# Windowed spectral mixing with a local convolution branch and scaled residual

A Trainium2 kernel in raw Bass, and a series of changes to it. Each change is traced through the code, then its result is given.

Earlier blocks build the DFT tables `G`, gather statistics and write a local convolution branch to `local_scratch`. The last block walks every batch in rows of `PS` image lines: in row k the tensor engine runs sixteen `s1` products, six query-key blocks and three `s2_v` blocks, and `PLAN` interleaves steps for row k-1 (`kl`) and the final products of row k-2 (`kf`). The scalar and vector engines follow the same block order with `PLAN_ACT` and `PLAN_DVE`, the Pool engine scales the residual, and the sync engine issues the loads and stores. Banks 0 to 3 rotate among the `s1`, query-key and v products, while banks 4 to 7 serve the inverse DFT, centering, variance, transposes and final products. Counting semaphores order the engines; most start at 1, which `after` adds to its count, while `v_act` starts at 2.

## The inputs

The reference program's inputs, by name, type and shape:

~~~text
x: float32 [4, 64, 512, 512]
L0_conv_w: float32 [1, 1, 3]
L1_conv_dl1_w1: float32 [16, 16]
L1_conv_dl1_b1: float32 [16]
L1_conv_dl1_w2: float32 [144, 16]
L1_conv_dl1_b2: float32 [144]
L1_conv_dl2_w1: float32 [16, 16]
L1_conv_dl2_b1: float32 [16]
L1_conv_dl2_w2: float32 [400, 16]
L1_conv_dl2_b2: float32 [400]
L1_conv_fs_hid_w: float32 [144, 48]
L1_conv_fs_hid_b: float32 [144]
L1_conv_fs_dw_w: float32 [144, 3, 3]
L1_conv_fs_dw_b: float32 [144]
L1_conv_fs_ln_w: float32 [48]
L1_conv_fs_ln_b: float32 [48]
L1_conv_fs_out_w: float32 [48, 48]
L1_conv_fs_out_b: float32 [48]
L1_conv_last_w: float32 [64, 64]
L1_conv_last_b: float32 [64]
~~~

## The kernel

This version passes the check below. Parts that the changes do not touch are left out, as marked.

~~~python
from contextlib import ExitStack
import numpy as np
import concourse.bass as bass
from concourse import mybir
F32 = mybir.dt.float32
F16 = mybir.dt.float16
ALU = mybir.AluOpType
ACT = mybir.ActivationFunctionType
AX = mybir.AxisListType.X
C = 64
NL = 16
NF = C - NL
PS = 8
WIN = PS + 2
NWIN = WIN * WIN
PX = PS * PS
NSPEC = 128
NG = 2 * NSPEC + PX
HID_SCALE = 64.0
SPEC_SCALE = 8.0
LO = 64
SETK = 9 + 25 + 2
LB_ROWS = 122
EPS_GN = 1e-5
EPS_LN = 1e-6
QKB = 8
VB = 16
# ... lines 28 to 41 left out
def dft_tables():
    rows = spectral_rows()
    y, x = np.meshgrid(np.arange(PS), np.arange(PS), indexing="ij")
    E = np.zeros((10, NG, NWIN + 1))
# ... lines 46 to 100 left out
def program(nc, t):
    x, out, scratch = t["x"], t["out"], t["local_scratch"]
    B, _, H, W = x.shape
    HW = H * W
    HH = H // 2
    NPR = H // PS
    PW = W // PS
    NPAIR = PW // 2
    SR = 8
    NST = HH // SR
    NCH = NPAIR // 8
    NS1 = PW // 4
    NQK, NV = NF // QKB, NF // VB
    HWID = W // 2
    NRG = PS * HWID // 512
    RPG = PS // NRG
    BANDS = bands(H)
    NB = len(BANDS)
    assert W == 512 and NPAIR % 8 == 0 and NST % 2 == 0 and NS1 == 16 and NRG == 4
    ctx = ExitStack()
    with ctx:
        def sb(name, shape, dt=F32):
            return ctx.enter_context(nc.sbuf_tensor(name, shape, dt))
        def sem(name):
            return ctx.enter_context(nc.semaphore(name))
        banks = ctx.enter_context(nc.psum_tensor("banks", [128, 8, 512], F32))
        K = {n: sb(n, list(t[n].shape)) for n in ("center", "chan_avg", "identity", "inverse")}
# ... lines 128 to 141 left out
        G = [sb(f"G_{part}", [NWIN + 1, NF, NG], F16) for part in ("hi", "lo")]
# ... lines 143 to 152 left out
        K["diagonals"] = early.enter_context(nc.sbuf_tensor("diagonals", [128, 138], F32))
        local_k = early.enter_context(nc.sbuf_tensor("local_k", [128, B * NL + 1, SETK], F32))
        with ExitStack() as st:
            for n in ("pair_avg", "quad_avg", "from_prev", "from_next", "pick_half0", "pick_half1",
                      "pick_freq", "pick_out", "side0", "side1", "ones_row", "w_scale", "bias_scale", "spread"):
                K[n] = st.enter_context(nc.sbuf_tensor(n, list(t[n].shape), F32))
            def sb1(name, shape):
                return st.enter_context(nc.sbuf_tensor(name, shape, F32))
            def sem1(name):
                return st.enter_context(nc.semaphore(name))
# ... lines 163 to 168 left out
            V = {n: sb1(f"c_{n}", [128, B]) for n in (
                "mean", "var", "mc", "d", "e", "vc", "M", "d1", "e1", "v1", "i1", "r", "s", "t1", "t2",
                "g", "rg", "a", "m2", "a2", "v2", "bb", "d2", "e2", "v3", "i2", "r2", "A", "B", "bm", "Am")}
            BS = sb1("BS", [128, 10, B])
            H0 = sb1("H0", [NL, 8, B])
            H1 = sb1("H1", [NL, 8, B])
            CS = sb1("CS", [NL, 2, B])
            TOT = sb1("TOT", [NL, B])
            hid = [sb1(f"hid{n}", [NL, B]) for n in (1, 2)]
            ST = sb1("ST", [NL, B, 9])
            PR = sb1("PR", [NL, B, 9])
            KB = sb1("KB", [NL, B, SETK])
            pooled2 = sb1("pooled2", [NL, B])
            pooled2s = sb1("pooled2s", [NL, B])
            AB = sb1("AB", [NF + 1, 2, B])
# ... lines 184 to 199 left out
            NCONST = [0]
            x_halves = x.rearrange("b c (h r) w -> b (c h) (r w)", h=2)
            with nc.Block() as block:
                @block.sync
                def _(sp):
                    def load(dst, src):
                        sp.dma_start(dst, src).then_inc(s_const, 16)
                        NCONST[0] += 16
                    for n in K:
                        load(K[n][:, :], t[n][:, :])
                    load(gate_w[:, :], t["gate_w"][:, :])
                    for n in (0, 1):
                        load(w1T[n][:, :], t[f"mlp{n + 1}_w1T"][:, :])
                        load(b1[n][:, :], t[f"mlp{n + 1}_b1"][:, :])
                        load(w2T[n][:, :, :], t[f"mlp{n + 1}_w2T"][:, :, :])
                        load(b2[n][:, :], t[f"mlp{n + 1}_b2"][:, :])
                    load(hid_wb[:, :], t["hid_wb"][:, :])
                    load(dw_wb[:, :], t["dw_wb"][:, :])
                    load(ln_w[:, :], t["ln_w"][:, :])
                    load(ln_b[:, :], t["ln_b"][:, :])
                    for s in range(2):
                        load(out_w2[:, s, :], t["out_w"][:, :])
                        load(last_wT[:, s, :], t["last_wT"][NL:C, :])
                    load(out_b[:, :], t["out_b"][:, :])
                    load(last_b[:, :], t["last_b"][:, :])
                    sp.wait_ge(s_set, 1)
                    for s in range(2):
                        load(final_w[2 * NF + NL * s:2 * NF + NL * (s + 1), s, :], t["last_wT"][0:NL, :])
                    for b in range(B):
                        for h in range(2):
                            sp.dma_start(edge[h:128:2, b, :], x[b, :, h * (H - 1), :]).then_inc(edge_in, 16)
                    for n in range(NG // 32):
                        if n:
                            sp.wait_ge(table_mm, n)
                        sp.dma_start(ebuf[:, :], t["dft"][n]).then_inc(table_in, 16)
                    with sp.Fori(0, B) as b:
                        with sp.Fori(0, NST // 2) as n2:
                            for par in range(2):
                                sp.wait_ge(stat_done, b * NST + n2 * 2 + par + 1)
                                sp.sem_inc(sp_passed, 1)
                                sp.dma_start(xs[:, par, :], x_halves[b, :, bass.ds((n2 * 2 + par) * SR * W, SR * W)]
                                             ).then_inc(x_in[par], 16)
                @block.gpsimd
                def _(pool):
                    nc.gpsimd.memset(final_w[:, :, :], 0.0).then_inc(s_set, 1)
                    nc.gpsimd.memset(eps_gn[:, :], EPS_GN).then_inc(s_set, 1)
                    nc.gpsimd.memset(eps_ln[:, :], EPS_LN).then_inc(s_set, 1)
                    nc.gpsimd.memset(ones49[:, :], 1.0).then_inc(s_set, 1)
                    nc.gpsimd.memset(local_k[:, B * NL, :], 0.0).then_inc(s_set, 1)
                    for part in hid_m:
                        nc.gpsimd.memset(part[:, :, :], 0.0).then_inc(s_set, 1)
# ... lines 251 to 321 left out
                def _(act):
                    act.wait_ge(s_const, NCONST[0])
                    for n in range(NG // 32):
                        act.wait_ge(table_mm, n + 1)
                        for j in range(4):
                            nc.scalar.copy(G[0][:, :, 32 * n + 8 * j:32 * n + 8 * (j + 1)].rearrange("p c f -> p f c"),
                                           banks[0:NWIN + 1, j, 0:8 * NF].rearrange("p (f c) -> p f c", c=NF)
                                           ).then_inc(table_hi, 1)
                    act.wait_ge(s_set, 4)
                    act.wait_ge(prep_dve, 5)
                    nc.scalar.activation(V["r"][:, :], V["i1"][:, :], ACT.Sqrt).then_inc(prep_act, 1)
                    nc.scalar.activation(V["g"][:, :], V["t2"][:, :], ACT.Sigmoid).then_inc(prep_act, 1)
                    act.wait_ge(prep_dve, 8)
                    nc.scalar.activation(V["r2"][:, :], V["i2"][:, :], ACT.Sqrt).then_inc(prep_act, 1)
                    act.wait_ge(prep_pe, 8)
                    nc.scalar.activation(hid[0][:, :], banks[0:NL, 6, 0:B], ACT.Relu, bias=b1[0][:, :]
                                         ).then_inc(prep_act, 1)
                    act.wait_ge(prep_pe, 10)
                    nc.scalar.activation(hid[1][:, :], banks[0:NL, 7, 0:B], ACT.Relu, bias=b1[1][:, :]
                                         ).then_inc(prep_act, 1)
                @block.vector
                def _(dve):
# ... lines 344 to 366 left out
                    with dve.Fori(0, B) as b:
                        with dve.Fori(0, NST // 2) as n2:
                            for par in range(2):
                                n = n2 * 2 + par
                                dve.wait_ge(x_in[par], 16 * (b * (NST // 2) + n2) + 16)
                                for r in range(SR):
                                    v.bn_stats(stats[:, b, n * SR + r, :], xs[:, par, r * W:(r + 1) * W])
# ... lines 374 to 381 left out
                    def tt(o, a, c, op):
                        return v.tensor_tensor(V[o][:, :], V[a][:, :], V[c][:, :], op)
# ... lines 384 to 422 left out
                    dve.wait_ge(prep_act, 3)
                    link(tt("A", "a", "r2", ALU.mult))
                    link(tt("B", "bm", "r2", ALU.mult))
                    dve.wait_ge(edge_in, 32 * B)
                    v.tensor_reduce(BS[:, 0, :], edge[:, :, :], AX, ALU.add)
# ... lines 428 to 491 left out
        with ExitStack() as st:
            def sb3(name, shape):
                return st.enter_context(nc.sbuf_tensor(name, shape, F32))
            def sem3(name):
                return st.enter_context(nc.semaphore(name))
# ... lines 497 to 513 left out
            NSTEP = 2 * NB
            LAG = min(4, NSTEP)
            with nc.Block() as block:
                def cells():
                    return [(n, n // NB, n % NB) for n in range(NSTEP)]
                def store_local(sp, k, n, b, c2):
                    ch, bd = n // NB, n % NB
                    r0, r1 = BANDS[bd][0]
                    sp.wait_ge(l_y2, k * NSTEP + n + 3)
                    sp.sem_inc(sp_passed, 1)
                    sp.dma_start(scratch[b, c2 * 2 + ch, r0:r1, :], y2[0:r1 - r0, n % 2, :]
                                 ).then_inc(l_st[n % 2], 16)
                @block.sync
                def _(sp):
                    sp.sem_inc(l_st[0], 1)
                    sp.sem_inc(l_st[1], 1)
                    with sp.Fori(0, B) as b:
                        with sp.Fori(0, NL // 2) as c2:
                            k = b * (NL // 2) + c2
                            for n, ch, bd in cells():
                                z0, z1 = BANDS[bd][2]
                                sp.wait_ge(l_z, k * NSTEP + n + 1)
                                sp.sem_inc(sp_passed, 1)
                                sp.dma_start(xl[0:z1 - z0, n % 2, :], x[b, c2 * 2 + ch, z0:z1, :]
                                             ).then_inc(l_in[n % 2], 16)
                                if n >= LAG:
                                    store_local(sp, k, n - LAG, b, c2)
                            for n in range(NSTEP - LAG, NSTEP):
                                store_local(sp, k, n, b, c2)
                    for n in (0, 1):
                        sp.wait_ge(l_st[n], 1 + 16 * (B * NL // 2) * NB)
# ... lines 545 to 550 left out
                def _(act):
                    act.sem_inc(l_z, 2)
                    act.sem_inc(l_y1, 2)
                    act.wait_ge(l_set, 2)
                    with act.Fori(0, B) as b:
                        with act.Fori(0, NL // 2) as c2:
                            k = b * (NL // 2) + c2
                            for n, ch, bd in cells():
                                z0, z1 = BANDS[bd][2]
                                act.wait_ge(l_in[n % 2], 16 * (k * NB + n // 2 + 1))
                                act.wait_ge(l_p1, k * NSTEP + n + 1)
                                act.wait_ge(l_T, 2 * k + ch + 1)
                                nc.scalar.activation(zl[0:z1 - z0, n % 2, 1:W + 1], xl[0:z1 - z0, n % 2, :],
                                                     ACT.Identity, bias=taps[0:z1 - z0, ch, 35:36],
                                                     scale=taps[0:z1 - z0, ch, 34:35]).then_inc(l_z, 1)
                                if n >= 1:
                                    y1_out(act, k, n - 1)
                            y1_out(act, k, NSTEP - 1)
                @block.tensor
                def _(pe):
                    pe.sem_inc(l_p1, 2)
                    pe.sem_inc(l_p2, 2)
                    pe.wait_ge(l_set, 2)
                    def three(k, n):
                        ch, bd = n // NB, n % NB
                        (r0, r1), (a0, a1), (z0, z1) = BANDS[bd]
                        pe.wait_ge(l_z, k * NSTEP + n + 3)
                        pe.wait_ge(l_y1, k * NSTEP + n + 1)
                        off = a0 - z0
                        for dx in range(3):
                            last = nc.tensor.matmul(banks[0:a1 - a0, n % 2, :],
                                                    T3[0:z1 - z0, ch, dx, off:off + a1 - a0],
                                                    zl[0:z1 - z0, n % 2, dx:dx + W], start=dx == 0, stop=dx == 2)
                        last.then_inc(l_p1, 1)
                    def five(k, n):
                        ch, bd = n // NB, n % NB
                        (r0, r1), (a0, a1), (z0, z1) = BANDS[bd]
                        pe.wait_ge(l_y1, k * NSTEP + n + 3)
                        pe.wait_ge(l_y2, k * NSTEP + n + 1)
                        off = r0 - a0
                        for dx in range(5):
                            last = nc.tensor.matmul(banks[0:r1 - r0, 2 + n % 2, :],
                                                    T5[0:a1 - a0, ch, dx, off:off + r1 - r0],
                                                    y1[0:a1 - a0, n % 2, dx:dx + W], start=dx == 0, stop=dx == 4)
                        last.then_inc(l_p2, 1)
                    with pe.Fori(0, B) as b:
                        with pe.Fori(0, NL // 2) as c2:
                            k = b * (NL // 2) + c2
                            for n in range(NSTEP):
                                if n % NB == 0:
                                    pe.wait_ge(l_T, 2 * k + n // NB + 1)
                                three(k, n)
                                if n:
                                    five(k, n - 1)
                            five(k, NSTEP - 1)
                @block.vector
                def _(dve):
                    v = nc.vector
                    for n in (0, 1):
                        v.memset(zl[:, n, :], 0.0)
                        last = v.memset(y1[:, n, :], 0.0)
                    last.then_inc(l_set, 2)
                    dve.sem_inc(l_y2, 2)
                    dve.sem_inc(l_chain, 1)
                    def matrices(cell, ch):
                        base = cell * 34 + 1
                        v.tensor_copy(taps[:, ch, :], local_k[:, bass.ds(cell, 1), :]
                                      .rearrange("p a q -> p (a q)")).then_inc(l_chain, 1)
                        dve.wait_ge(l_chain, base + 1)
                        n = 1
                        for T, side, first in ((T3, 3, 0), (T5, 5, 9)):
                            for ky in range(side):
                                if ky:
                                    dve.wait_ge(l_chain, base + n)
                                for dx in range(side):
                                    s = 3 + ky - side // 2
                                    tap = taps[:, ch, first + ky * side + dx:first + ky * side + dx + 1]
                                    diagonal = K["diagonals"][:, s:s + 132]
                                    if ky == 0:
                                        i = v.tensor_scalar(T[:, ch, dx, :], diagonal, tap, None, ALU.mult)
                                    else:
                                        i = v.scalar_tensor_tensor(T[:, ch, dx, :], diagonal, tap, T[:, ch, dx, :],
                                                                   ALU.mult, ALU.add)
                                    n += 1
                                    i.then_inc(l_T if n == 35 else l_chain, 1)
                                if n in (10, 20, 30):
                                    yield
                    def y2_out(k, n):
                        r0, r1 = BANDS[n % NB][0]
                        dve.wait_ge(l_p2, k * NSTEP + n + 3)
                        dve.wait_ge(l_st[n % 2], 16 * (k * NB + n // 2) + 1)
                        v.tensor_copy(y2[0:r1 - r0, n % 2, :], banks[0:r1 - r0, 2 + n % 2, :]).then_inc(l_y2, 1)
                    for _part in matrices(0, 0):
                        pass
                    with dve.Fori(0, B * NL // 2) as k:
                        for ch in range(2):
                            parts = matrices(2 * k + ch + 1, 1 - ch)
                            for n in range(ch * NB, (ch + 1) * NB):
                                next(parts, None)
                                if n == (ch + 1) * NB - 1:
                                    for _part in parts:
                                        pass
                                y2_out(k, n)
# ... lines 654 to 676 left out
        cur_set = sem("batch_coefficients_set")
        wins_hi = sem("windows_high_parts")
        wins_lo = sem("windows_low_parts")
        s1_mm = sem("s1_products")
        s1_act = sem("hidden_high_parts")
        s1_dve = sem("hidden_low_parts")
        qk_mm = sem("qk_products")
        qk_act = sem("k_spectra_copied")
        qk_dve = sem("spectral_products")
        v_mm = sem("v_products")
        v_act = sem("v_copied")
        o_mm = sem("inverse_dft")
        o_act = sem("inverse_dft_copied")
        oc_mm = sem("centered")
        sq_act = sem("squared")
        var_mm = sem("variance")
        ln_act = sem("variance_log")
        r_act = sem("rstd_ready")
        vt_mm = sem("v_transposed")
        t_dve = sem("normed_ready")
        y_dve = sem("mixed_ready")
        fin_mm = sem("final_products")
        fin_dve = sem("final_sums")
        xr_in = sem("residual_x_in")
        y2_in = sem("local_branch_in")
        xa_done = sem("residual_scaled")
        stored = sem("output_stored")
        BO, BOC, BVAR, BVT = 4, 5, 6, 7
        BCEN = (BOC, BO)
        BFIN = (BVAR, BVT)
        def after(eng, s, count):
            eng.wait_ge(s, count + 1)
        BLOCKS = [f"s{m}" for m in range(NS1)] + [f"q{q}" for q in range(NQK)] + [f"v{r}" for r in range(NV)]
        PLAN = {"s1": ["o0"], "s2": ["f0"], "s4": ["o1"], "s5": ["f1"], "s7": ["o2"], "s8": ["f2"],
                "s10": ["o3"], "s11": ["f3"], "s13": ["c0"], "s15": ["c1", "r0", "t0"],
                "q1": ["r1"], "q2": ["c2", "t1"], "q3": ["r2", "c3"], "q4": ["r3", "t2"], "q5": ["t3"]}
        PLAN_ACT = {"s1": ["o0"], "s4": ["o1"], "s7": ["o2"], "s10": ["o3"], "s13": ["c0"], "s15": ["c1", "r0"],
                    "q1": ["r1", "w0"], "q2": ["c2", "w1"], "q3": ["r2", "c3"], "q4": ["r3"],
                    "q5": ["w2"], "v0": ["w3"]}
        PLAN_DVE = {"s2": ["f0"], "s5": ["f1"], "s8": ["f2"], "s11": ["f3"],
                    "q0": ["n0"], "q1": ["n1"], "q2": ["w0"], "q3": ["w1", "n2"], "q4": ["n3"], "q5": ["w2"],
                    "v0": ["w3"]}
        def rows_of_batch(eng, b, row):
            k0 = b * NPR
            row(k0, None, None, True)
            row(k0 + 1, k0, None, True)
            with eng.Fori(2, NPR - 1) as j:
                row(k0 + j, k0 + j - 1, k0 + j - 2, True)
            row(k0 + (NPR - 1), k0 + (NPR - 2), k0 + (NPR - 3), False)
            row(None, k0 + (NPR - 1), k0 + (NPR - 2), False)
            row(None, None, k0 + (NPR - 1), False)
        def run_row(plan, main, steps, k, kl, kf, following):
            for block in BLOCKS:
                if k is not None:
                    main[block[0]](k, int(block[1:]))
                for step in plan.get(block, ()):
                    kind, n = step[0], int(step[1:])
# ... lines 734 to 741 left out
        def window_part(i):
            return i * (W // 4), (i + 1) * (W // 4) + (2 if i == 3 else 0)
        def s1_slot(m):
            return (m + 1) % 2 * 2
        with nc.Block() as block:
            @block.gpsimd
            def _(pool):
                nc.gpsimd.memset(band[:, :, :], 1.0).then_inc(m_set, 1)
                nc.gpsimd.memset(hidden[0][:, :, :], 1.0).then_inc(m_set, 1)
                nc.gpsimd.memset(hidden[1][:, :, :], 0.0).then_inc(m_set, 1)
                nc.gpsimd.memset(wins[:, :], 0.0).then_inc(m_set, 1)
                nc.gpsimd.memset(osb[:, :, :], 0.0).then_inc(m_set, 1)
                nc.gpsimd.memset(sq[:, :, :], 0.0).then_inc(m_set, 1)
                pool.wait_ge(m_set, 6)
                nc.gpsimd.memset(band[:, :, 0:1], 0.0).then_inc(m_set, 1)
                nc.gpsimd.memset(band[:, :, W + 1:W + 2], 0.0).then_inc(m_set, 1)
                pool.sem_inc(xa_done, 1)
                with pool.Fori(0, B) as b:
                    pool.wait_ge(cur_set, b + 1)
                    pool.sem_inc(pool_passed, 1)
                    with pool.Fori(0, NPR) as j:
                        k = b * NPR + j
                        after(pool, xr_in, 32 * (k + 1))
                        pool.sem_inc(pool_passed, 1)
                        nc.gpsimd.tensor_scalar(xa[:, :, :], xa[:, :, :], a_cur[:, :], c_cur[:, :],
                                                ALU.mult, ALU.add).then_inc(xa_done, 1)
            @block.sync
            def _(sp):
                for s in (xr_in, y2_in, stored):
                    sp.sem_inc(s, 1)
                sp.sem_inc(band_in, 1)
                sp.wait_ge(m_set, 8)
                def load_band(b, k, j, y0, n, at):
                    sp.dma_start(band[0:NF, at:at + n, 1:W + 1], x[b, NL:C, bass.ds(y0, n), :]
                                 ).then_inc(band_in, 16)
                def set_row(r, source):
                    if source == "zeros":
                        sp.dma_start(band[:, r, 1:W + 1], t["zeros"][:, :]).then_inc(edge_rows_in, 16)
                    else:
                        sp.dma_start(band[NF:NF + 1, r, 1:W + 1], t["ones"][:, :]).then_inc(edge_rows_in, 16)
                def load_rest(b, k, j):
                    after(sp, fin_dve, 4 * k)
                    sp.sem_inc(sp_passed, 1)
                    after(sp, fin_mm, 4 * k)
                    sp.sem_inc(sp_passed, 1)
                    for s in range(2):
                        sp.dma_start(xa[C * s:C * (s + 1), :, :],
                                     x[b, :, bass.ds(j * PS, PS), HWID * s:HWID * (s + 1)]).then_inc(xr_in, 16)
                        p = 2 * NF + NL * s
                        sp.dma_start(mixed[p:p + NL, :, :],
                                     scratch[b, :, bass.ds(j * PS, PS), HWID * s:HWID * (s + 1)]).then_inc(y2_in, 16)
                def store(b, k, j):
                    after(sp, fin_dve, 4 * (k + 1))
                    sp.sem_inc(sp_passed, 1)
                    for s in range(2):
                        sp.dma_start(out[b, :, bass.ds(j * PS, PS), HWID * s:HWID * (s + 1)],
                                     ot[C * s:C * (s + 1), :, :]).then_inc(stored, 16)
                def band_free(k):
                    after(sp, wins_lo, 4 * k)
                    sp.sem_inc(sp_passed, 1)
                with sp.Fori(0, B) as b:
                    k0 = b * NPR
                    band_free(k0)
                    set_row(0, "zeros")
                    set_row(WIN - 1, "ones")
                    sp.wait_ge(edge_rows_in, 64 * b + 32)
                    load_band(b, k0, 0, 0, PS + 1, 1)
                    band_free(k0 + 1)
                    set_row(0, "ones")
                    sp.wait_ge(edge_rows_in, 64 * b + 48)
                    load_band(b, k0 + 1, 1, PS - 1, WIN, 0)
                    band_free(k0 + 2)
                    load_band(b, k0 + 2, 2, 2 * PS - 1, WIN, 0)
                    load_rest(b, k0, 0)
                    band_free(k0 + 3)
                    load_band(b, k0 + 3, 3, 3 * PS - 1, WIN, 0)
                    with sp.Fori(4, NPR - 1) as j:
                        band_free(k0 + j)
                        load_band(b, k0 + j, j, j * PS - 1, WIN, 0)
                        store(b, k0 + j - 4, j - 4)
                        load_rest(b, k0 + j - 3, j - 3)
                    j = NPR - 1
                    band_free(k0 + j)
                    set_row(WIN - 1, "zeros")
                    sp.wait_ge(edge_rows_in, 64 * b + 64)
                    load_band(b, k0 + j, j, j * PS - 1, WIN - 1, 0)
                    for j in range(NPR - 4, NPR):
                        store(b, k0 + j - 1, j - 1)
                        load_rest(b, k0 + j, j)
                    store(b, k0 + NPR - 1, NPR - 1)
                sp.wait_ge(stored, 32 * B * NPR + 1)
            @block.tensor
            def _(pe):
                for s in (s1_mm, qk_mm, v_mm, o_mm, oc_mm, var_mm, vt_mm, fin_mm):
                    pe.sem_inc(s, 1)
                pe.wait_ge(m_set, 8)
                def s1(k, m):
                    if m == 1:
                        pe.wait_ge(v_act, 3 * k + 2)
                    elif m >= 2:
                        after(pe, s1_dve, 16 * k + m - 1)
                    after(pe, wins_lo, 4 * k + min(m // 4 + 1 + (m % 4 == 3), 4))
                    if m == 0:
                        pe.wait_ge(v_act, 3 * k - 1 + 2)
                    for i in range(4):
                        x0 = (4 * m + i) * PS
                        for part in range(2):
                            last = nc.tensor.matmul(banks[:, s1_slot(m) + i // 2, i % 2 * 3 * NF:(i % 2 + 1) * 3 * NF],
                                                    wins[:, x0 * WIN:x0 * WIN + 128], hid_cur[part][:, :],
                                                    start=part == 0, stop=part == 1)
                    last.then_inc(s1_mm, 1)
                def split_product(to, ch, columns, o):
                    for n, (g, h) in enumerate(((0, 1), (0, 0), (1, 0))):
                        last = nc.tensor.matmul(to, G[g][:, ch, columns], hidden[h][:, o, :], start=n == 0, stop=n == 2)
                    return last
                def s2_qk(k, q):
                    if q == 0:
                        after(pe, s1_dve, 16 * k + 16)
                    elif q >= 2:
                        after(pe, qk_dve, 6 * k + q - 1)
                    for part in range(2):
                        for c in range(QKB):
                            ch = q * QKB + c
                            last = split_product(banks[:, q % 2 * 2 + part, c * PW:(c + 1) * PW], ch,
                                                 slice(part * NSPEC, (part + 1) * NSPEC), part * NF + ch)
                    last.then_inc(qk_mm, 1)
                def s2_v(k, r):
                    if r < 2:
                        after(pe, qk_dve, 6 * k + 5 + r)
                    else:
                        pe.wait_ge(v_act, 3 * k + 1 + 2)
                    for c in range(VB):
                        ch = r * VB + c
                        last = split_product(banks[0:PX, r % 2 * 2 + c // 8, c % 8 * PW:(c % 8 + 1) * PW], ch,
                                             slice(2 * NSPEC, NG), 2 * NF + ch)
                    last.then_inc(v_mm, 1)
                def chunk_out(bank, i):
                    return banks[0:2 * NF, bank, :].rearrange("p (y i x) -> p y i x", y=PS, i=8)[:, :, i, :]
                def inverse_dft(k, c):
                    after(pe, t_dve, 4 * k)
                    after(pe, o_act, 4 * k + c)
                    for i in range(8):
                        last = nc.tensor.matmul(chunk_out(BO, i),
                                                prod[:, 8 * c + i, :, :].rearrange("p s c -> p (s c)"),
                                                K["inverse"][:, :].rearrange("p (y x) -> p y x", y=PS),
                                                start=True, stop=True)
                    last.then_inc(o_mm, 1)
                def center(k, c):
                    after(pe, o_act, 4 * k + (c + 1 if c == 0 else NCH))
                    after(pe, t_dve, 4 * k + max(c - 1, 0))
                    nc.tensor.matmul(banks[:, BCEN[c % 2], :], K["center"][:, :], osb[:, c, :],
                                     start=True, stop=True).then_inc(oc_mm, 1)
                def variance(k, c):
                    if c == 0:
                        after(pe, fin_dve, 4 * k)
                    after(pe, ln_act, 4 * k + c)
                    after(pe, sq_act, 4 * k + c + 1)
                    nc.tensor.matmul(banks[:, BVAR, :], K["chan_avg"][:, :], sq[:, c % 2, :],
                                     start=True, stop=True).then_inc(var_mm, 1)
                def transpose_v(k, c):
                    after(pe, y_dve, 4 * k + c)
                    pe.sem_inc(pe_passed, 1)
                    for i in range(8):
                        last = nc.tensor.transpose(chunk_out(BVT, i),
# ... lines 906 to 908 left out
                def final(k, f):
                    if f == 0:
                        after(pe, y_dve, 4 * k + 4)
                        after(pe, y2_in, 32 * (k + 1))
                        after(pe, ln_act, 4 * k + 4)
                    elif f >= 2:
                        after(pe, fin_dve, 4 * k + f - 1)
# ... lines 916 to 918 left out
                def row(*which):
                    run_row(PLAN, {"s": s1, "q": s2_qk, "v": s2_v},
                            {"o": inverse_dft, "c": center, "r": variance, "t": transpose_v, "f": final}, *which)
                with pe.Fori(0, B) as b:
                    pe.wait_ge(cur_set, b + 1)
                    rows_of_batch(pe, b, row)
            def hidden_at(part, m):
                return hidden[part][0:NWIN, :, 4 * m:4 * m + 4].rearrange("p o (b t) -> p b t o", b=2)
            def hidden_from(m):
                return banks[0:NWIN, s1_slot(m):s1_slot(m) + 2, 0:6 * NF].rearrange("p b (t o) -> p b t o", t=2)
            def window_at(p, lo, hi):
                return wins[p:p + NF + 1, lo * WIN:hi * WIN].rearrange("p (x y) -> p x y", y=WIN)
            @block.scalar
            def _(act):
                nc.scalar.preload_act_table_set("natural_log_exp_and_others")
                for s in (wins_hi, s1_act, qk_act, o_act, sq_act, ln_act, r_act):
                    act.sem_inc(s, 1)
                act.sem_inc(v_act, 2)
                def window_hi(k, i):
                    if i == 0:
                        after(act, band_in, 16 * (k + 1))
                    lo, hi = window_part(i)
                    nc.scalar.activation(window_at(0, lo, hi), band[:, :, lo:hi].rearrange("p y x -> p x y"),
                                         ACT.Copy, scale=in_a_cur[:, :]).then_inc(wins_hi, 1)
                def hidden_hi(k, m):
                    after(act, s1_mm, 16 * k + m + 1)
                    nc.scalar.activation(hidden_at(0, m), hidden_from(m), ACT.Copy, scale=1 / HID_SCALE
                                         ).then_inc(s1_act, 1)
                def copy_k(k, q):
                    after(act, qk_mm, 6 * k + q + 1)
                    after(act, qk_dve, 6 * k + max(q - 1, 0))
                    nc.scalar.copy(kspec[:, q % 2, :], banks[:, q % 2 * 2 + 1, :]).then_inc(qk_act, 1)
                def copy_v(k, r):
                    after(act, v_mm, 3 * k + r + 1)
                    nc.scalar.activation(vpix[:, :, :, r * VB:(r + 1) * VB].rearrange("p i s c -> p c s i"),
                                         banks[0:PX, r % 2 * 2:r % 2 * 2 + 2, :]
                                         .rearrange("p b (c s i) -> p (b c) s i", s=2, i=NPAIR),
                                         ACT.Copy, scale=1 / SPEC_SCALE).then_inc(v_act, 1)
                def copy_o(k, c):
                    after(act, o_mm, 4 * k + c + 1)
                    nc.scalar.copy(osb[0:2 * NF, c, :], banks[0:2 * NF, BO, :]).then_inc(o_act, 1)
                def square(k, c):
                    after(act, oc_mm, 4 * k + c + 1)
                    nc.scalar.activation(sq[0:2 * NF, c % 2, :], banks[0:2 * NF, BCEN[c % 2], :], ACT.Square
                                         ).then_inc(sq_act, 1)
                def inverse_deviation(k, c):
                    after(act, var_mm, 4 * k + c + 1)
                    after(act, t_dve, 4 * k + max(c - 1, 0))
                    nc.scalar.activation(rstd[:, c % 2, :], banks[0:2 * NF, BVAR, :], ACT.Ln,
                                         bias=eps_ln[0:2 * NF, :]).then_inc(ln_act, 1)
                    after(act, ln_act, 4 * k + c + 1)
                    nc.scalar.activation(rstd[:, c % 2, :], rstd[:, c % 2, :], ACT.Exp, scale=-0.5).then_inc(r_act, 1)
                def row(*which):
                    run_row(PLAN_ACT, {"s": hidden_hi, "q": copy_k, "v": copy_v},
                            {"o": copy_o, "c": square, "r": inverse_deviation, "w": window_hi}, *which)
                act.wait_ge(m_set, 8)
                with act.Fori(0, B) as b:
                    act.wait_ge(cur_set, b + 1)
                    for i in range(4):
                        window_hi(b * NPR, i)
                    rows_of_batch(act, b, row)
            @block.vector
            def _(dve):
                v = nc.vector
                for s in (wins_lo, s1_dve, qk_dve, t_dve, y_dve, fin_dve):
                    dve.sem_inc(s, 1)
                def window_lo(k, i):
                    after(dve, wins_hi, 4 * k + i + 1)
                    lo, hi = window_part(i)
                    v.scalar_tensor_tensor(window_at(LO, lo, hi), band[:, :, lo:hi].rearrange("p y x -> p x y"),
                                           in_a_cur[:, :], window_at(0, lo, hi), ALU.mult, ALU.subtract
                                           ).then_inc(wins_lo, 1)
                def norm(k, c):
                    after(dve, r_act, 4 * k + c + 1)
                    after(dve, y_dve, 4 * k + c)
                    v.scalar_tensor_tensor(normed[:, :], banks[0:2 * NF, BCEN[c % 2], :], ln_w[:, :], rstd[:, c % 2, :],
                                           ALU.mult, ALU.mult).then_inc(t_dve, 1)
                    after(dve, t_dve, 4 * k + c + 1)
                    after(dve, vt_mm, 4 * k + c + 1)
                    v.scalar_tensor_tensor(mixed[0:2 * NF, :, 64 * c:64 * (c + 1)],
                                           normed[:, :].rearrange("p (y x) -> p y x", y=PS), ln_b[:, :],
                                           banks[0:2 * NF, BVT, :].rearrange("p (y x) -> p y x", y=PS),
                                           ALU.add, ALU.mult).then_inc(y_dve, 1)
                def final(k, f):
                    if f == 0:
                        after(dve, xa_done, k + 1)
                        after(dve, stored, 32 * k)
                    after(dve, fin_mm, 4 * k + f + 1)
                    rows = slice(f * RPG, (f + 1) * RPG)
                    v.tensor_tensor(ot[:, rows, :], banks[:, BFIN[f % 2], :]
                                    .rearrange("p (r x) -> p r x", r=RPG), xa[:, rows, :], ALU.add).then_inc(fin_dve, 1)
                def hidden_lo(k, m):
                    after(dve, s1_act, 16 * k + m + 1)
                    v.scalar_tensor_tensor(hidden_at(1, m), hidden_from(m), 1 / HID_SCALE, hidden_at(0, m),
                                           ALU.mult, ALU.subtract).then_inc(s1_dve, 1)
                def spectral_product(k, q):
                    after(dve, qk_mm, 6 * k + q + 1)
                    after(dve, qk_act, 6 * k + q + 1)
                    v.tensor_tensor(prod[:, :, :, q * QKB:(q + 1) * QKB].rearrange("p i s c -> p c s i"),
                                    banks[:, q % 2 * 2, :].rearrange("p (c s i) -> p c s i", s=2, i=NPAIR),
                                    kspec[:, q % 2, :].rearrange("p (c s i) -> p c s i", s=2, i=NPAIR),
                                    ALU.mult).then_inc(qk_dve, 1)
                def row(*which):
                    run_row(PLAN_DVE, {"s": hidden_lo, "q": spectral_product, "v": lambda k, r: None},
                            {"n": norm, "f": final, "w": window_lo}, *which)
                dve.wait_ge(m_set, 8)
                with dve.Fori(0, B) as b:
                    for part in range(2):
                        v.tensor_copy(hid_cur[part][:, :], hid_m[part][:, bass.ds(b, 1), :].rearrange("p b o -> p (b o)"))
                    v.tensor_copy(in_a_cur[:, :], in_a[:, bass.ds(b, 1)])
                    v.tensor_copy(a_cur[:, :], res_a[:, bass.ds(b, 1)])
                    v.tensor_copy(c_cur[:, :], res_c[:, bass.ds(b, 1)]).then_inc(cur_set, 1)
                    for i in range(4):
                        window_lo(b * NPR, i)
                    rows_of_batch(dve, b, row)
def kernel(**inputs):
# ... lines 1035 to 1038 left out
    def a(name):
        return _np.asarray(inputs[name])
    def twice(v):
        return _np.concatenate([v, v]).reshape(-1, 1)
# ... lines 1043 to 1046 left out
    B, _, H, W = a("x").shape
# ... lines 1048 to 1051 left out
    for n, side in ((1, 3), (2, 5)):
        pre = f"L1_conv_dl{n}_"
        arrays[f"mlp{n}_w1T"] = a(pre + "w1").T
        arrays[f"mlp{n}_b1"] = a(pre + "b1").reshape(NL, 1)
        arrays[f"mlp{n}_w2T"] = a(pre + "w2").reshape(NL, side * side, NL).transpose(2, 1, 0)
        arrays[f"mlp{n}_b2"] = a(pre + "b2").reshape(NL, side * side)
    arrays["hid_wb"] = _np.concatenate([a("L1_conv_fs_hid_w").T, a("L1_conv_fs_hid_b")[None]])
# ... lines 1059 to 1068 left out
    t = {n: nc.dram_tensor(f"in_{n}_dram", v.shape, f32, kind="ExternalInput").ap() for n, v in arrays.items()}
    t["out"] = nc.dram_tensor("out_0_dram", (B, C, H, W), f32, kind="ExternalOutput").ap()
    t["local_scratch"] = nc.dram_tensor("local_scratch", (B, NL, H, W), f32, kind="Internal").ap()
# ... lines 1072 to 1075 left out
~~~

## The check

Each version is built for the chip and then run in the instruction-level simulator with its race detector on. The run must end, and the outputs must be finite and agree with the reference within bounds. A version can fail by a data race (a PSUM bank conflict among them), a semaphore race, a deadlock, NaN or inf, wrong values, a read of memory that it has not written, or a refusal by the build. The simulator fills memory that was never written with NaN and refuses most reads of bytes that still belong to an earlier tile.

## Change 1, to the kernel above

~~~diff
--- before.py
+++ after.py
@@ -707,15 +707,16 @@
         def after(eng, s, count):
             eng.wait_ge(s, count + 1)
         BLOCKS = [f"s{m}" for m in range(NS1)] + [f"q{q}" for q in range(NQK)] + [f"v{r}" for r in range(NV)]
-        PLAN = {"s1": ["o0"], "s2": ["f0"], "s4": ["o1"], "s5": ["f1"], "s7": ["o2"], "s8": ["f2"],
-                "s10": ["o3"], "s11": ["f3"], "s13": ["c0"], "s15": ["c1", "r0", "t0"],
-                "q1": ["r1"], "q2": ["c2", "t1"], "q3": ["r2", "c3"], "q4": ["r3", "t2"], "q5": ["t3"]}
-        PLAN_ACT = {"s1": ["o0"], "s4": ["o1"], "s7": ["o2"], "s10": ["o3"], "s13": ["c0"], "s15": ["c1", "r0"],
-                    "q1": ["r1", "w0"], "q2": ["c2", "w1"], "q3": ["r2", "c3"], "q4": ["r3"],
-                    "q5": ["w2"], "v0": ["w3"]}
-        PLAN_DVE = {"s2": ["f0"], "s5": ["f1"], "s8": ["f2"], "s11": ["f3"],
-                    "q0": ["n0"], "q1": ["n1"], "q2": ["w0"], "q3": ["w1", "n2"], "q4": ["n3"], "q5": ["w2"],
-                    "v0": ["w3"]}
+        PLAN = {"s0": ["o0"], "s1": ["o1"], "s2": ["f0"], "s3": ["o2"], "s4": ["f1"], "s5": ["o3"],
+                "s6": ["o4"], "s7": ["f2"], "s8": ["o5"], "s9": ["o6"], "s10": ["f3"], "s11": ["o7"],
+                "s12": ["c0"], "s14": ["r0"], "s15": ["c1", "t0"],
+                "q1": ["r1"], "q2": ["c2", "t1"], "q3": ["r2"], "q4": ["c3", "t2"], "q5": ["r3"], "v1": ["t3"]}
+        PLAN_ACT = {"s1": ["o0"], "s5": ["o1"], "s8": ["o2"], "s11": ["o3"], "s12": ["c0"], "s14": ["r0"],
+                    "s15": ["c1"], "q1": ["r1", "w0"], "q2": ["c2", "w1"], "q3": ["r2", "w2"],
+                    "q4": ["c3", "w3"], "q5": ["r3"]}
+        PLAN_DVE = {"s2": ["f0"], "s4": ["f1"], "s7": ["f2"], "s10": ["f3"],
+                    "q0": ["n0"], "q1": ["n1"], "q2": ["w0"], "q3": ["w1", "n2"], "q4": ["w2"], "q5": ["w3"],
+                    "v1": ["n3"]}
         def rows_of_batch(eng, b, row):
             k0 = b * NPR
             row(k0, None, None, True)
@@ -810,22 +811,24 @@
                     set_row(0, "ones")
                     sp.wait_ge(edge_rows_in, 64 * b + 48)
                     load_band(b, k0 + 1, 1, PS - 1, WIN, 0)
+                    load_rest(b, k0, 0)
                     band_free(k0 + 2)
                     load_band(b, k0 + 2, 2, 2 * PS - 1, WIN, 0)
-                    load_rest(b, k0, 0)
                     band_free(k0 + 3)
                     load_band(b, k0 + 3, 3, 3 * PS - 1, WIN, 0)
                     with sp.Fori(4, NPR - 1) as j:
+                        store(b, k0 + j - 4, j - 4)
+                        load_rest(b, k0 + j - 3, j - 3)
                         band_free(k0 + j)
                         load_band(b, k0 + j, j, j * PS - 1, WIN, 0)
-                        store(b, k0 + j - 4, j - 4)
-                        load_rest(b, k0 + j - 3, j - 3)
                     j = NPR - 1
+                    store(b, k0 + j - 4, j - 4)
+                    load_rest(b, k0 + j - 3, j - 3)
                     band_free(k0 + j)
                     set_row(WIN - 1, "zeros")
                     sp.wait_ge(edge_rows_in, 64 * b + 64)
                     load_band(b, k0 + j, j, j * PS - 1, WIN - 1, 0)
-                    for j in range(NPR - 4, NPR):
+                    for j in range(NPR - 3, NPR):
                         store(b, k0 + j - 1, j - 1)
                         load_rest(b, k0 + j, j)
                     store(b, k0 + NPR - 1, NPR - 1)
@@ -877,15 +880,18 @@
                     last.then_inc(v_mm, 1)
                 def chunk_out(bank, i):
                     return banks[0:2 * NF, bank, :].rearrange("p (y i x) -> p y i x", y=PS, i=8)[:, :, i, :]
-                def inverse_dft(k, c):
-                    after(pe, t_dve, 4 * k)
-                    after(pe, o_act, 4 * k + c)
-                    for i in range(8):
+                def inverse_dft(k, half):
+                    c = half // 2
+                    if half % 2 == 0:
+                        after(pe, t_dve, 4 * k)
+                        after(pe, o_act, 4 * k + c)
+                    for i in range(half % 2 * 4, half % 2 * 4 + 4):
                         last = nc.tensor.matmul(chunk_out(BO, i),
                                                 prod[:, 8 * c + i, :, :].rearrange("p s c -> p (s c)"),
                                                 K["inverse"][:, :].rearrange("p (y x) -> p y x", y=PS),
                                                 start=True, stop=True)
-                    last.then_inc(o_mm, 1)
+                    if half % 2:
+                        last.then_inc(o_mm, 1)
                 def center(k, c):
                     after(pe, o_act, 4 * k + (c + 1 if c == 0 else NCH))
                     after(pe, t_dve, 4 * k + max(c - 1, 0))
~~~

The change rearranges `PLAN`, `PLAN_ACT` and `PLAN_DVE`, splits each `inverse_dft` chunk into two halves of four matmuls, and issues `store` and `load_rest` earlier on the sync queue. Two things are to be checked: whether `o_mm` rises exactly once per chunk, after all eight of its matmuls, and whether every wait in the new engine and queue orders can be met by work issued ahead of it.

`inverse_dft(k, half)` issues matmuls 0 to 3 for an even half and 4 to 7 for an odd one, and `last.then_inc(o_mm, 1)` stands under `if half % 2:`. `PLAN` lists `o0` to `o7` in order, so `o_mm` rises four times a row, each time after eight matmuls.

On the sync queue, `store` of row j-4 waits for finals that run in row j-2, whose band is already loaded, so those waits can be met. The new `PLAN` also puts `t3` in `v1`. In row k the tensor engine issues `s2_v(k, 0)`, `s2_v(k, 1)` and only then `transpose_v(k - 1, 3)`, which turns row k-1's `vpix` into bank `BVT`.

`copy_v(k, 0)` waits for `after(act, v_mm, 3 * k + r + 1)`, a count that `s2_v(k, 0)` completes, and overwrites channels 0 to 15 of the single `vpix` for all 32 pairs. `t3` waits for `y_dve` at 4(k-1)+3, which does not cover that copy. From a batch's second row on, the transpose's read and the copy's write are unordered, and chunk 3 can receive the wrong row's values.

Verdict: it fails with a data race.

Result: the version failed with a data race.

~~~text
RaceCondition: Single-core race (core 0)
READ(vpix) without proper synchronization with prior op WRITE(vpix) which is Activation instruction #761, but this READ is only synchronized with Activation instructions through #758.
Prior Instruction I-6007 : ACT Activation wait:S[v_products]>=R[Activation_tmp_6004] out=[dt.float32@vpix_set:[[3072, 64], [1, 16], [48, 2], [96, 32]]] in=[dt.float32@banks_set:[[4096, 64], [1, 1024]], 0, 0.125, 0] func=ActivationFunctionType.Copy  update:S[v_copied]++1
Current Instruction I-3868 :  PE Matmult out=[dt.float32@banks_set+3584:[[4096, 96], [64, 8], [1, 8]]] in=[dt.float32@identity_set:[[64, 64], [1, 64]], dt.float32@vpix_set+2304:[[3072, 64], [1, 96]]] start_tensor_calc=True stop_tensor_calc=True is_transpose=True tile_size=(64, 128) tile_position=(0, 0) 
~~~

## Change 2, to the kernel above

~~~diff
--- before.py
+++ after.py
@@ -707,15 +707,16 @@
         def after(eng, s, count):
             eng.wait_ge(s, count + 1)
         BLOCKS = [f"s{m}" for m in range(NS1)] + [f"q{q}" for q in range(NQK)] + [f"v{r}" for r in range(NV)]
-        PLAN = {"s1": ["o0"], "s2": ["f0"], "s4": ["o1"], "s5": ["f1"], "s7": ["o2"], "s8": ["f2"],
-                "s10": ["o3"], "s11": ["f3"], "s13": ["c0"], "s15": ["c1", "r0", "t0"],
-                "q1": ["r1"], "q2": ["c2", "t1"], "q3": ["r2", "c3"], "q4": ["r3", "t2"], "q5": ["t3"]}
-        PLAN_ACT = {"s1": ["o0"], "s4": ["o1"], "s7": ["o2"], "s10": ["o3"], "s13": ["c0"], "s15": ["c1", "r0"],
-                    "q1": ["r1", "w0"], "q2": ["c2", "w1"], "q3": ["r2", "c3"], "q4": ["r3"],
-                    "q5": ["w2"], "v0": ["w3"]}
-        PLAN_DVE = {"s2": ["f0"], "s5": ["f1"], "s8": ["f2"], "s11": ["f3"],
-                    "q0": ["n0"], "q1": ["n1"], "q2": ["w0"], "q3": ["w1", "n2"], "q4": ["n3"], "q5": ["w2"],
-                    "v0": ["w3"]}
+        PLAN = {"s0": ["o0"], "s1": ["o1"], "s2": ["f0"], "s3": ["o2"], "s4": ["f1"], "s5": ["o3"],
+                "s6": ["o4"], "s7": ["f2"], "s8": ["o5"], "s9": ["o6"], "s10": ["f3"], "s11": ["o7"],
+                "s12": ["c0"], "s14": ["r0"], "s15": ["c1", "t0"],
+                "q1": ["r1"], "q2": ["c2", "t1"], "q3": ["r2"], "q4": ["c3", "t2"], "q5": ["t3", "r3"]}
+        PLAN_ACT = {"s1": ["o0"], "s5": ["o1"], "s8": ["o2"], "s11": ["o3"], "s12": ["c0"], "s14": ["r0"],
+                    "s15": ["c1"], "q1": ["r1", "w0"], "q2": ["c2", "w1"], "q3": ["r2", "w2"],
+                    "q4": ["c3", "w3"], "q5": ["r3"]}
+        PLAN_DVE = {"s2": ["f0"], "s4": ["f1"], "s7": ["f2"], "s10": ["f3"],
+                    "q0": ["n0"], "q1": ["n1"], "q2": ["w0"], "q3": ["w1", "n2"], "q4": ["w2"], "q5": ["w3"],
+                    "v1": ["n3"]}
         def rows_of_batch(eng, b, row):
             k0 = b * NPR
             row(k0, None, None, True)
@@ -810,9 +811,9 @@
                     set_row(0, "ones")
                     sp.wait_ge(edge_rows_in, 64 * b + 48)
                     load_band(b, k0 + 1, 1, PS - 1, WIN, 0)
+                    load_rest(b, k0, 0)
                     band_free(k0 + 2)
                     load_band(b, k0 + 2, 2, 2 * PS - 1, WIN, 0)
-                    load_rest(b, k0, 0)
                     band_free(k0 + 3)
                     load_band(b, k0 + 3, 3, 3 * PS - 1, WIN, 0)
                     with sp.Fori(4, NPR - 1) as j:
@@ -825,7 +826,7 @@
                     set_row(WIN - 1, "zeros")
                     sp.wait_ge(edge_rows_in, 64 * b + 64)
                     load_band(b, k0 + j, j, j * PS - 1, WIN - 1, 0)
-                    for j in range(NPR - 4, NPR):
+                    for j in range(NPR - 3, NPR):
                         store(b, k0 + j - 1, j - 1)
                         load_rest(b, k0 + j, j)
                     store(b, k0 + NPR - 1, NPR - 1)
@@ -877,10 +878,12 @@
                     last.then_inc(v_mm, 1)
                 def chunk_out(bank, i):
                     return banks[0:2 * NF, bank, :].rearrange("p (y i x) -> p y i x", y=PS, i=8)[:, :, i, :]
-                def inverse_dft(k, c):
-                    after(pe, t_dve, 4 * k)
-                    after(pe, o_act, 4 * k + c)
-                    for i in range(8):
+                def inverse_dft(k, half):
+                    c = half // 2
+                    if half % 2 == 0:
+                        after(pe, t_dve, 4 * k)
+                        after(pe, o_act, 4 * k + c)
+                    for i in range(half % 2 * 4, half % 2 * 4 + 4):
                         last = nc.tensor.matmul(chunk_out(BO, i),
                                                 prod[:, 8 * c + i, :, :].rearrange("p s c -> p (s c)"),
                                                 K["inverse"][:, :].rearrange("p (y x) -> p y x", y=PS),
~~~

The change rearranges the three plans, splits `inverse_dft` into halves, moves the first `load_rest` earlier, and starts the closing `store`/`load_rest` loop at `NPR - 3`. Two things are to be checked: whether every row of a batch still gets exactly one `store` and one `load_rest`, and whether the `o_mm` count that `copy_o` awaits stands for all eight matmuls of its chunk.

`with sp.Fori(4, NPR - 1) as j:` stores rows 0 to NPR-6 and loads the rest of rows 1 to NPR-5. The closing loop now stores NPR-4 to NPR-2 and loads NPR-3 to NPR-1. Row NPR-5 is never stored and row NPR-4 never gets its `load_rest`, so SP would wait in `store` for a `final` that itself waits on `y2_in`. That stall lies near the end of a batch.

`last.then_inc(o_mm, 1)` carries no test of `half`, so `o_mm` rises after every four matmuls, eight times a row. In row 1, where `kl` is 0, `copy_o(0, 0)` waits for `o_mm` at 2, and the start of 1 plus `o0` gives 2.

On the scalar engine that copy also follows `hidden_hi(1, 1)`, which covers `s1(1, 1)`. The tensor engine issues `o1` after that product, and its matmuls 4 to 7 write bank 4 while the copy reads `banks[0:2 * NF, BO, :]`. Nothing orders the two, so this collision in row 1 is met long before the missing row.

Verdict: it fails with a data race.

Result: the version failed with a data race.

~~~text
PsumBankConflict: PSUM bank conflict (core 0): Activation READ(banks) and the earlier PE WRITE(banks) both use PSUM bank 4, partitions 0-31, and nothing orders them: the earlier instruction is PE instruction #3534 and engine Activation is only synchronized with PE instructions through #3530. Two engines may not access one 2048-byte PSUM bank within the same 32-partition quadrant at the same time, reads included and whether or not their bytes overlap (here partitions 0-95 on PE and 0-95 on Activation): the bank is one single-ported RAM per partition and the hardware does not arbitrate. On trn2 the NEFF runs to completion and NRT reports TRAINIUM_NC_ERROR_TYPE_PSUM_COLLISION (NRT_EXEC_COMPLETED_WITH_ERR, code 1004), a colliding read can return corrupted data and a colliding Activation or DVE write is mostly dropped; measured for every pairing of a PE write, an Activation read or write and a DVE read or write in one block, clean across quadrants and across banks. Order the two with a semaphore wait, or put them on different banks. (neuron-cc's scheduler fences such pairs, in a pass concourse does not run; Tile serializes the accesses to each PSUM bank.)
[cut]
~~~

## Change 3, to the kernel above

~~~diff
--- before.py
+++ after.py
@@ -837,12 +837,12 @@
                 pe.wait_ge(m_set, 8)
                 def s1(k, m):
                     if m == 1:
-                        pe.wait_ge(v_act, 3 * k + 2)
+                        after(pe, v_act, 3 * k)
                     elif m >= 2:
                         after(pe, s1_dve, 16 * k + m - 1)
                     after(pe, wins_lo, 4 * k + min(m // 4 + 1 + (m % 4 == 3), 4))
                     if m == 0:
-                        pe.wait_ge(v_act, 3 * k - 1 + 2)
+                        pe.wait_ge(v_act, 3 * k)
                     for i in range(4):
                         x0 = (4 * m + i) * PS
                         for part in range(2):
@@ -869,7 +869,7 @@
                     if r < 2:
                         after(pe, qk_dve, 6 * k + 5 + r)
                     else:
-                        pe.wait_ge(v_act, 3 * k + 1 + 2)
+                        after(pe, v_act, 3 * k + 1)
                     for c in range(VB):
                         ch = r * VB + c
                         last = split_product(banks[0:PX, r % 2 * 2 + c // 8, c % 8 * PW:(c % 8 + 1) * PW], ch,
@@ -931,9 +931,8 @@
             @block.scalar
             def _(act):
                 nc.scalar.preload_act_table_set("natural_log_exp_and_others")
-                for s in (wins_hi, s1_act, qk_act, o_act, sq_act, ln_act, r_act):
+                for s in (wins_hi, s1_act, qk_act, v_act, o_act, sq_act, ln_act, r_act):
                     act.sem_inc(s, 1)
-                act.sem_inc(v_act, 2)
                 def window_hi(k, i):
                     if i == 0:
                         after(act, band_in, 16 * (k + 1))
~~~

The change starts `v_act` at one instead of two, alongside the other scalar-engine semaphores, and rewrites the three tensor-engine waits on it. Two things are to be checked: whether each rewritten threshold in `s1` and `s2_v` stands for the same number of finished `copy_v` calls as before, and whether the `m == 0` wait on `3 * k` is sound in the first row, where it is zero.

`copy_v` adds 1 to `v_act` per call, three per row. From a start of 2, the old thresholds 3k+2, 3k+1+2 and 3k-1+2 stood for 3k, 3k+1 and 3k-1 finished copies. The start is now 1. `after(pe, v_act, 3 * k)` asks for 3k+1, `after(pe, v_act, 3 * k + 1)` asks for 3k+2, and `pe.wait_ge(v_act, 3 * k)` adds nothing. Less the start, these are again 3k, 3k+1 and 3k-1.

So `s1(k, 1)` follows `copy_v(k - 1, 2)` and `s2_v(k, 2)` follows `copy_v(k, 0)`, both pairs on banks 0 and 1. `s1(k, 0)` follows `copy_v(k - 1, 1)`, the reader of banks 2 and 3.

In row 0 the bare wait asks for 0 and passes at once, even before the scalar engine's starting increment. There `s1(0, 0)` writes banks 2 and 3, and no earlier row has a `copy_v` to read them. In row 1 it asks for 3, which is the start plus two copies, and copy two is `copy_v(0, 1)`. Every order is kept.

Verdict: it passes the check.

Result: the version passed the check.

## Change 4, to the kernel above

~~~diff
--- before.py
+++ after.py
@@ -837,7 +837,7 @@
                 pe.wait_ge(m_set, 8)
                 def s1(k, m):
                     if m == 1:
-                        pe.wait_ge(v_act, 3 * k + 2)
+                        after(pe, v_act, 3 * k)
                     elif m >= 2:
                         after(pe, s1_dve, 16 * k + m - 1)
                     after(pe, wins_lo, 4 * k + min(m // 4 + 1 + (m % 4 == 3), 4))
~~~

The change rewrites the wait on `v_act` in `s1` for `m == 1` as `after(pe, v_act, 3 * k)`. Two things are to be checked: whether `copy_v(k - 1, 2)` has finished reading banks 0 and 1 before `s1(k, 1)` writes them, and whether the new threshold agrees with the two counts that `v_act` is given at the start.

`s1_slot(1)` is 0, so `s1(k, 1)` writes banks 0 and 1 on 128 partitions. `copy_v(k - 1, 2)`, the copy numbered 3k, reads the same banks, since `r % 2 * 2` is 0 for r = 2. The tensor engine issues `s2_v(k - 1, 2)`, `s1(k, 0)` and `s1(k, 1)` in succession. The `wins_lo` wait asks for 4k+1 finished parts, the last being the first window part of row k, which inside a batch the scalar engine handled in `q1` of row k-1, ahead of the copies. Only `v_act` can hold the product back.

`act.sem_inc(v_act, 2)` gives the start, and `after(pe, v_act, 3 * k)` asks for 3k+1, which is 3k-1 copies. That equals the threshold `3 * k - 1 + 2` already passed for `m == 0`, so the new wait holds back nothing more.

In row 0 there is no earlier copy. In row 1 the threshold is 4, met by `copy_v(0, 0)` and `copy_v(0, 1)`, while `copy_v(0, 2)` is not waited for. Its read of bank 0 and the write of `s1(1, 1)` are unordered, and the two engines collide there.

Verdict: it fails with a data race.

Result: the version failed with a data race.

~~~text
PsumBankConflict: PSUM bank conflict (core 0): PE WRITE(banks) and the earlier Activation READ(banks) both use PSUM bank 0, partitions 0-31, and nothing orders them: the earlier instruction is Activation instruction #718 and engine PE is only synchronized with Activation instructions through #717. Two engines may not access one 2048-byte PSUM bank within the same 32-partition quadrant at the same time, reads included and whether or not their bytes overlap (here partitions 0-63 on Activation and 0-127 on PE): the bank is one single-ported RAM per partition and the hardware does not arbitrate. On trn2 the NEFF runs to completion and NRT reports TRAINIUM_NC_ERROR_TYPE_PSUM_COLLISION (NRT_EXEC_COMPLETED_WITH_ERR, code 1004), a colliding read can return corrupted data and a colliding Activation or DVE write is mostly dropped; measured for every pairing of a PE write, an Activation read or write and a DVE read or write in one block, clean across quadrants and across banks. Order the two with a semaphore wait, or put them on different banks. (neuron-cc's scheduler fences such pairs, in a pass concourse does not run; Tile serializes the accesses to each PSUM bank.)
[cut]
~~~

## Change 5, to the kernel above

~~~diff
--- before.py
+++ after.py
@@ -816,16 +816,18 @@
                     band_free(k0 + 3)
                     load_band(b, k0 + 3, 3, 3 * PS - 1, WIN, 0)
                     with sp.Fori(4, NPR - 1) as j:
+                        store(b, k0 + j - 4, j - 4)
+                        load_rest(b, k0 + j - 3, j - 3)
                         band_free(k0 + j)
                         load_band(b, k0 + j, j, j * PS - 1, WIN, 0)
-                        store(b, k0 + j - 4, j - 4)
-                        load_rest(b, k0 + j - 3, j - 3)
                     j = NPR - 1
+                    store(b, k0 + j - 4, j - 4)
+                    load_rest(b, k0 + j - 3, j - 3)
                     band_free(k0 + j)
                     set_row(WIN - 1, "zeros")
                     sp.wait_ge(edge_rows_in, 64 * b + 64)
                     load_band(b, k0 + j, j, j * PS - 1, WIN - 1, 0)
-                    for j in range(NPR - 4, NPR):
+                    for j in range(NPR - 3, NPR):
                         store(b, k0 + j - 1, j - 1)
                         load_rest(b, k0 + j, j)
                     store(b, k0 + NPR - 1, NPR - 1)
~~~

The change puts `store` and `load_rest` ahead of `band_free` and `load_band` in the sync engine's loop and last-band step, and shortens the closing loop by one row. Two things are to be checked: whether each row is still stored and has its rest loaded exactly once, and whether the `fin_dve` and `fin_mm` waits can be met before band `j` is loaded.

The prologue loads the rest of row 0. `with sp.Fori(4, NPR - 1) as j:` stores rows 0 to NPR-6 and loads the rest of rows 1 to NPR-5. The step `j = NPR - 1` adds the store of NPR-5 and the load of NPR-4. `for j in range(NPR - 3, NPR):` stores NPR-4 to NPR-2 and loads NPR-3 to NPR-1, and the closing line stores NPR-1. Both lists hold every row once, and `stored` reaches 32 * B * NPR + 1.

In iteration j, `store` waits for the four finals of row j-4, and `load_rest` of row j-3 waits for those same finals through `fin_dve` and `fin_mm`. `rows_of_batch` runs them in row j-2, in blocks `s2` to `s11`. They need row j-2's windows, from a band loaded earlier, plus row j-4's `load_rest` and the stores below row j-4, all issued before iteration j.

None of these needs band j, so SP gets past both waits. `band_free(k0 + j)` then needs row j-1's windows, made in row j-2 from `q1` on out of band j-1, which is already loaded.

Verdict: it passes the check.

Result: the version passed the check.

## Change 6, on top of change 5

~~~diff
--- before.py
+++ after.py
@@ -707,15 +707,16 @@
         def after(eng, s, count):
             eng.wait_ge(s, count + 1)
         BLOCKS = [f"s{m}" for m in range(NS1)] + [f"q{q}" for q in range(NQK)] + [f"v{r}" for r in range(NV)]
-        PLAN = {"s1": ["o0"], "s2": ["f0"], "s4": ["o1"], "s5": ["f1"], "s7": ["o2"], "s8": ["f2"],
-                "s10": ["o3"], "s11": ["f3"], "s13": ["c0"], "s15": ["c1", "r0", "t0"],
-                "q1": ["r1"], "q2": ["c2", "t1"], "q3": ["r2", "c3"], "q4": ["r3", "t2"], "q5": ["t3"]}
-        PLAN_ACT = {"s1": ["o0"], "s4": ["o1"], "s7": ["o2"], "s10": ["o3"], "s13": ["c0"], "s15": ["c1", "r0"],
-                    "q1": ["r1", "w0"], "q2": ["c2", "w1"], "q3": ["r2", "c3"], "q4": ["r3"],
-                    "q5": ["w2"], "v0": ["w3"]}
-        PLAN_DVE = {"s2": ["f0"], "s5": ["f1"], "s8": ["f2"], "s11": ["f3"],
-                    "q0": ["n0"], "q1": ["n1"], "q2": ["w0"], "q3": ["w1", "n2"], "q4": ["n3"], "q5": ["w2"],
-                    "v0": ["w3"]}
+        PLAN = {"s0": ["o0"], "s1": ["o1"], "s2": ["f0"], "s3": ["o2"], "s4": ["f1"], "s5": ["o3"],
+                "s6": ["o4"], "s7": ["f2"], "s8": ["o5"], "s9": ["o6"], "s10": ["f3"], "s11": ["o7"],
+                "s12": ["c0"], "s14": ["r0"], "s15": ["c1", "t0"],
+                "q1": ["r1"], "q2": ["c2", "t1"], "q3": ["r2"], "q4": ["c3", "t2"], "q5": ["t3", "r3"]}
+        PLAN_ACT = {"s1": ["o0"], "s5": ["o1"], "s8": ["o2"], "s11": ["o3"], "s12": ["c0"], "s14": ["r0"],
+                    "s15": ["c1"], "q1": ["r1", "w0"], "q2": ["c2", "w1"], "q3": ["r2", "w2"],
+                    "q4": ["c3", "w3"], "q5": ["r3"]}
+        PLAN_DVE = {"s2": ["f0"], "s4": ["f1"], "s7": ["f2"], "s10": ["f3"],
+                    "q0": ["n0"], "q1": ["n1"], "q2": ["w0"], "q3": ["w1", "n2"], "q4": ["w2"], "q5": ["w3"],
+                    "v1": ["n3"]}
         def rows_of_batch(eng, b, row):
             k0 = b * NPR
             row(k0, None, None, True)
@@ -879,15 +880,18 @@
                     last.then_inc(v_mm, 1)
                 def chunk_out(bank, i):
                     return banks[0:2 * NF, bank, :].rearrange("p (y i x) -> p y i x", y=PS, i=8)[:, :, i, :]
-                def inverse_dft(k, c):
-                    after(pe, t_dve, 4 * k)
-                    after(pe, o_act, 4 * k + c)
-                    for i in range(8):
+                def inverse_dft(k, half):
+                    c = half // 2
+                    if half % 2 == 0:
+                        after(pe, t_dve, 4 * k)
+                        after(pe, o_act, 4 * k + c)
+                    for i in range(half % 2 * 4, half % 2 * 4 + 4):
                         last = nc.tensor.matmul(chunk_out(BO, i),
                                                 prod[:, 8 * c + i, :, :].rearrange("p s c -> p (s c)"),
                                                 K["inverse"][:, :].rearrange("p (y x) -> p y x", y=PS),
                                                 start=True, stop=True)
-                    last.then_inc(o_mm, 1)
+                    if half % 2:
+                        last.then_inc(o_mm, 1)
                 def center(k, c):
                     after(pe, o_act, 4 * k + (c + 1 if c == 0 else NCH))
                     after(pe, t_dve, 4 * k + max(c - 1, 0))
~~~

The change rearranges `PLAN`, `PLAN_ACT` and `PLAN_DVE` and splits each `inverse_dft` chunk into two halves, with `o_mm` incremented by the second. Two things are to be checked: whether `t3` ahead of `r3` in `q5`, with `n3` in `v1`, leaves no circular wait among the engines, and whether bank `BO` is free throughout both halves of a chunk and complete when `copy_o` reads it.

In row k these steps serve `kl` = k-1. `t3` waits for `y_dve` at 4kl+3, given by `norm(kl, 2)` in the vector engine's `q3`; that norm needs `r2` and `t2`, which the tensor engine issues in `q3` and `q4`, ahead of `t3`. `r3` then waits for the scalar engine's `r2` in `q3` and `c3` in `q4`. `n3` in `v1` waits for `r_act` and `vt_mm`, both fed from `q5`. The next row's `o0` waits on `n3` through `t_dve`, and `n3` needs nothing issued after that `o0`. No circle closes, and `t3` stays ahead of `s2_v(k, 0)`, so `copy_v(k, 0)` finds `vpix` already read.

`BO` is bank 4 and also `BCEN[1]`. An even half waits on `t_dve` for the last norm that read the bank, and on `o_act` for the previous chunk's copy. Between halves only `s1` and final products run, on banks 0 to 3 and 6 to 7. The odd half alone raises `o_mm`, and matmuls complete in program order, so `copy_o` reads after all eight. `c1`, in `s15`, waits for all four copies before it writes `BO`.

Verdict: it passes the check.

Result: the version passed the check.
